# A change to a kernel

A Trainium2 kernel in Tile for eight cores. Each change is traced through the code before it is run; then its result is given, and at the end why.

## The inputs

From the reference program:

~~~python
kernel_name = 'mk_sandwich_d1_jaxref_r8_c62636'
~~~

The reference program's inputs, by name, type and shape, before any split over the cores:

~~~text
L0_attn_x: bfloat16 [16, 512, 128]
L0_attn_W_q: bfloat16 [128, 128]
L0_attn_b_q: bfloat16 [128]
L0_attn_W_k: bfloat16 [128, 128]
L0_attn_b_k: bfloat16 [128]
L0_attn_W_v: bfloat16 [128, 128]
L0_attn_b_v: bfloat16 [128]
L0_attn_W_o: bfloat16 [128, 128]
L0_attn_b_o: bfloat16 [128]
L0_attn_rel_k_table: bfloat16 [5, 8]
L0_attn_rel_v_table: bfloat16 [5, 8]
L0_ffn_router_w: bfloat16 [8, 128]
L0_ffn_router_bias: bfloat16 [8]
L0_ffn_sw1: bfloat16 [128, 256]
L0_ffn_sw3: bfloat16 [128, 256]
L0_ffn_sw2: bfloat16 [256, 128]
L0_ffn_ew1: bfloat16 [8, 128, 128]
L0_ffn_ew2: bfloat16 [8, 128, 128]
~~~

## The kernel

This version passes the check below. Parts that the changes do not touch are left out, as marked.

~~~python
import concourse.bass as bass
from concourse import mybir
FP32 = mybir.dt.float32
BF = mybir.dt.bfloat16
AF = mybir.ActivationFunctionType
ALU = mybir.AluOpType
AX = mybir.AxisListType
H = 16
NE = 8
SCALE = 8.0 ** -0.5
EPS = 1e-5
LIMIT = 70.0
def input_shard_spec():
    return {"L0_attn_x": (("core_a", "core_b", "hbm"), None, None)}
def kernel(tc, ins, outs):
    nc = tc.nc
    out = outs[0]
    g = {k.replace("L0_attn_", "").replace("L0_ffn_", ""): v for k, v in ins.items()}
    from contextlib import ExitStack
    with ExitStack() as st:
        cpool = st.enter_context(tc.sbuf_pool(name="const", bufs=1))
        wk = st.enter_context(tc.sbuf_pool(name="work", bufs=3))
        ppool = st.enter_context(tc.sbuf_pool(name="probs", bufs=12))
        big = st.enter_context(tc.psum_pool(name="big", bufs=4))
        accp = st.enter_context(tc.psum_pool(name="accp", bufs=1))
        misc = st.enter_context(tc.psum_pool(name="misc", bufs=1))
        dpool = st.enter_context(tc.tile_pool(name="dram", bufs=1, space=bass.MemoryType.DRAM))
        def C(shape, dt, name):
            return cpool.tile(shape, dt, name=name)
# ... lines 30 to 38 left out
        def load_x(lo, n):
            t = lo % 4
            nc.sync.dma_start(out=xt[:, lo // 4, 128 * t:128 * (t + n)].rearrange("p (t d) -> p t d", d=128),
                              in_=xv[:, lo // 4, t:t + n, :])
        def xtile(b, t):
            return xt[:, b, 128 * t:128 * t + 128]
# ... lines 45 to 75 left out
        def bias_columns():
            ps_c = misc.tile([128, 32], FP32, name="ps_c", tag="p0")
            nc.tensor.matmul(ps_c[:, 16:26], lhsT=tabx[:].rearrange("p h d -> p (h d)"),
                             rhs=ident[0:10, 0:10], start=True, stop=True)
            nc.tensor.matmul(ps_c[:, 8:11], lhsT=rowb[:], rhs=ident[0:3, 0:3], start=True, stop=True)
            nc.vector.tensor_copy(out=cols[:, 16:26], in_=ps_c[:, 16:26])
            nc.vector.tensor_copy(out=cols[:, 8:11], in_=ps_c[:, 8:11])
            nc.vector.tensor_scalar(out=kb3[:], in0=cols[:, 16:19], scalar1=cols[:, 9:10], scalar2=None, op0=ALU.add)
        def router_columns():
            ps_r = misc.tile([128, NE], FP32, name="ps_r", tag="p0")
            nc.tensor.matmul(ps_r[:], lhsT=rowr[:], rhs=ident[0:NE, 0:NE], start=True, stop=True)
            nc.vector.tensor_copy(out=cols[:, 0:8], in_=ps_r[:])
        rwT, vb3, kd = cols[:, 0:8], C([128, 3], FP32, "vb3"), C([128, 3], FP32, "kd")
        vb = C([128, H, 8], FP32, "vb")
        def late_constants():
            nc.gpsimd.tensor_tensor(out=vb[:], in0=bv_rep[:].rearrange("p (h d) -> p h d", d=8),
                                    in1=rv0_rep[:].unsqueeze(1).to_broadcast([128, H, 8]), op=ALU.add)
# ... lines 93 to 95 left out
        ew1 = C([128, NE, 128], BF, "ew1")
# ... lines 97 to 104 left out
        sel = C([128, NE, 128], BF, "sel")
# ... lines 106 to 111 left out
        def early_constants():
            nc.gpsimd.memset(ones[:], 1.0)
            nc.gpsimd.tensor_copy(out=identf[:], in_=ident[:])
            nc.gpsimd.tensor_copy(out=bones[:], in_=hm[:].unsqueeze(2).to_broadcast([128, H, 8]))
            nc.gpsimd.memset(pnum[:], 0.0)
            nc.gpsimd.affine_select(out=pnum[:, :, 0:8], in_=pnum[:, :, 0:8], pattern=[[-8, H], [-1, 8]],
                                    compare_op=ALU.not_equal, fill=1.0, base=0, channel_multiplier=1)
            nc.gpsimd.memset(pden[:], 0.0)
            nc.gpsimd.tensor_scalar(out=pden[:, :, 8], in0=hm[:], scalar1=0.125, scalar2=0.0, op0=ALU.mult, op1=ALU.add)
        def sel_constant():
            for e in range(NE):
                nc.gpsimd.tensor_copy(out=sel[:, e, :], in_=ident[:, e:e + 1].to_broadcast([128, 128]))
        def later_constants():
            nc.sync.dma_start(out=w["W_o"][:], in_=g["W_o"][:, :])
            nc.sync.dma_start(out=bo_rep[:], in_=g["b_o"][:].partition_broadcast(128))
            xp = g["x"][:, :, :].rearrange("b (u p i) d -> b u p i d", u=2, p=128, i=2)
            for j in range(4):
                nc.sync.dma_start(out=xt2[:, j, :, :], in_=xp[j // 2, j % 2])
            nc.sync.dma_start(out=rb_rep[:], in_=g["router_bias"][:].partition_broadcast(128))
            nc.sync.dma_start(out=sw1[:], in_=g["sw1"][:, :])
            nc.sync.dma_start(out=sw3[:], in_=g["sw3"][:, :])
            nc.sync.dma_start(out=sw2[:], in_=g["sw2"][:, :].rearrange("(c p) d -> p c d", p=128))
            nc.sync.dma_start(out=ew1[:], in_=g["ew1"][:, :, :].rearrange("e p h -> p e h"))
            nc.sync.dma_start(out=ew2[:], in_=g["ew2"][:, :, :].rearrange("e p h -> p e h"))
        def rel_columns():
            nc.vector.tensor_scalar(out=vb3[:], in0=cols[:, 21:24], scalar1=cols[:, 10:11], scalar2=None, op0=ALU.add)
            nc.vector.tensor_scalar(out=kd[:], in0=cols[:, 16:19], scalar1=cols[:, 16:17], scalar2=None,
                                    op0=ALU.subtract)
        def last_constants():
            nc.gpsimd.tensor_scalar(out=bos[:], in0=bo_rep[:], scalar1=1.0 / 128, scalar2=0.0, op0=ALU.mult, op1=ALU.add)
            nc.gpsimd.tensor_scalar(out=rb2[:], in0=rb_rep[:], scalar1=2.0, scalar2=0.0, op0=ALU.mult, op1=ALU.add)
            nc.gpsimd.tensor_scalar(out=sw2h[:], in0=sw2[:], scalar1=0.5, scalar2=0.0, op0=ALU.mult, op1=ALU.add)
        def rstd_of(mv, n, name):
            r = wk.tile([128, n], FP32, name=name + "_r")
            nc.vector.tensor_scalar(out=mv[:, :, 1], in0=mv[:, :, 1], scalar1=EPS, scalar2=None, op0=ALU.add)
            nc.gpsimd.tensor_tensor(out=r[:], in0=mv[:, :, 1], in1=neghalf[:, 0:n], op=ALU.pow)
            return r
        def ln_stats(srcs, name):
            n = len(srcs)
            stt = wk.tile([128, n, 6], FP32, name=name + "_st")
            mv = wk.tile([128, n, 2], FP32, name=name + "_mv")
            for i, s in enumerate(srcs):
                nc.vector.bn_stats(out=stt[:, i, :], in_=s)
            for i in range(n):
                nc.vector.bn_aggr(out=mv[:, i, :], in_=stt[:, i, :])
            return mv, rstd_of(mv, n, name)
        xnT = C([128, 2, 512], BF, "xnT")
        QT = C([128, 2, 512], BF, "QT")
        K0 = C([128, 2, 512], BF, "K0")
        kpad = [C([128, H, 512], BF, f"kpad{b}") for b in range(2)]
        numT = C([128, 2, 512], BF, "numT")
        denT = C([128, 2, 512], BF, "denT")
        def head(b, t0, nt):
# ... lines 165 to 167 left out
            xn = wk.tile([128, nt, 128], BF, name="xn")
# ... lines 169 to 173 left out
            pt = misc.tile([128, nt, 128], BF, name="pt", tag="m")
# ... lines 175 to 178 left out
            pk = misc.tile([128, n], FP32, name="pk", tag="p0")
            nc.tensor.matmul(pk[:], lhsT=w["W_k"][:], rhs=xnT[:, b, lo:lo + n], start=True, stop=True)
            pq = misc.tile([128, n], FP32, name="pq", tag="p1")
# ... lines 182 to 190 left out
            pv = misc.tile([128, n], FP32, name="pv", tag="m")
# ... lines 192 to 194 left out
            def values():
                nc.vector.tensor_tensor(out=vaug[:, 4 * b + t0:4 * b + t0 + nt, :, 0:8],
                                        in0=pv[:].rearrange("p (t h d) -> p t h d", t=nt, d=8),
                                        in1=vb[:].unsqueeze(1).to_broadcast([128, nt, H, 8]), op=ALU.add)
# ... lines 199 to 210 left out
        def diag(b, lo, n):
            l1 = max(lo, 1)
            z = l1 - lo
            T = wk.tile([128, 2, n], BF, name="T")
# ... lines 215 to 221 left out
            pc = misc.tile([128, 2, n], FP32, name="pc", tag="m")
# ... lines 223 to 226 left out
            E = wk.tile([128, 2, n], BF, name="E")
# ... lines 228 to 230 left out
            pv = misc.tile([128, 2, n], FP32, name="pvd", tag="m")
            nc.tensor.matmul(pv[:, 0, :], lhsT=w["W_v"][:], rhs=xnT[:, b, lo:lo + n], start=True, stop=True)
            nc.tensor.matmul(pv[:, 1, z:n], lhsT=w["W_v"][:], rhs=xnT[:, b, l1 - 1:lo + n - 1], start=True, stop=True)
            t1 = wk.tile([128, n], BF, name="t1")
# ... lines 235 to 242 left out
            nc.vector.tensor_tensor(out=denT[:, b, lo:lo + n], in0=E[:, 0, :], in1=E[:, 1, :], op=ALU.add)
        units = [(0, 0, 2), (0, 256, 2), (1, 0, 2), (1, 256, 2)]
        def attn_steps(q0, nt, last=False):
            t0 = q0 // 128
            steps = []
            for gp in range(2):
                h8 = range(8 * gp, 8 * gp + 8)
                if nt == 1:
                    steps += [[(h, kb, q0, 128) for h in h8] for kb in range(t0, -1, -1)]
                    continue
                wide = [[(4 * hg + i, kb, q0, 256) for i in range(4)] for hg in (2 * gp, 2 * gp + 1)
                        for kb in range(t0 + 1)]
                tri = [[(h, t0 + 1, q0 + 128, 128) for h in h8]]
                steps += wide + tri
            if nt == 1:
                steps = [s for kb in range(t0 + 1) for s in (steps[kb], steps[t0 + 1 + kb])]
            if last:
                steps.sort(key=lambda s: -s[0][1])
            return [s[i * len(s) // 2:(i + 1) * len(s) // 2] for s in steps for i in range(2)]
        last_mask = [None]
        def scores(b, step):
            wd = step[0][3]
            S = big.tile([128, 512], FP32, name="S", tag="S")
            rel = step[0][2] - 128 * step[0][1]
            per = 512 // wd
            for i, (h, kb, q0, _) in enumerate(step):
                nc.tensor.matmul(S[:, i * wd:(i + 1) * wd], lhsT=kpad[b][:, h, 128 * kb:128 * kb + 128],
                                 rhs=QT[:, b, q0:q0 + wd], start=True, stop=True, skip_group_check=True)
            P = ppool.tile([128, 512], BF, name="P")
            ex = nc.scalar.activation(out=P[:], in_=S[:], func=AF.Exp, scale=SCALE)
            if rel <= 128:
                cut = min(wd, 129) if rel == 0 else 1
                Pb = P[:].rearrange("p (n w) -> p n w", w=wd)[:, :, 0:cut]
                last_mask[0] = nc.gpsimd.affine_select(out=Pb, in_=Pb, pattern=[[0, per], [1, cut]], compare_op=ALU.is_ge,
                                                       fill=0.0, base=rel - 2, channel_multiplier=-1)
            return P, ex
        def weigh(b, u0, step, P, acc, first):
            wd = step[0][3]
            for i, (h, kb, q0, _) in enumerate(step):
                for o in range(0, wd, 128):
                    nc.tensor.matmul(acc[:, (q0 + o - u0) // 128, h, :], lhsT=P[:, i * wd + o:i * wd + o + 128],
                                     rhs=vaug[:, 4 * b + kb, h, :], start=first, stop=False, skip_group_check=True)
                    first = False
        def finish_acc(b, q0, nt, acc):
            for qt in range(nt):
                q = q0 + 128 * qt
                nc.tensor.matmul(acc[:, qt, :, :], lhsT=numT[:, b, q:q + 128], rhs=pnum[:], start=False,
                                 stop=False, skip_group_check=True)
                nc.tensor.matmul(acc[:, qt, :, :], lhsT=denT[:, b, q:q + 128], rhs=pden[:], start=False,
                                 stop=(qt == nt - 1), skip_group_check=True)
            rc = wk.tile([128, nt, H], FP32, name="rc")
            O = wk.tile([128, nt, H, 8], BF, name="O")
            with tc.high_priority():
                nc.vector.reciprocal(out=rc[:], in_=acc[:, :, :, 8])
                nc.vector.tensor_tensor(out=O[:], in0=acc[:, :, :, 0:8],
                                        in1=rc[:].unsqueeze(3).to_broadcast([128, nt, H, 8]), op=ALU.mult)
            return O
        def transposed(src, nt, tag, dt=BF, idt=None):
            pt = misc.tile([128, nt, 128], dt, name="pt2", tag=tag)
            for i in range(nt):
                nc.tensor.transpose(pt[:, i, :], src[:, i, :], (idt or ident)[:])
            return pt
        def ptag(j):
            return "m" if j >= 3 else f"p{j % 2}"
        def silu(j, f):
            n, tag, xhT = 128 * units[j][2], ptag(j), f["xhT"]
            nt = units[j][2]
            gs = cpool.tile([128, 2, n], BF, name=f"gs{j}")
            cc = 2 // nt
            for c in range(0, 2, cc):
                p1 = misc.tile([128, 2, cc, n], FP32, name="p1", tag=tag)
                for k, ws in enumerate((sw1, sw3)):
                    for d in range(cc):
                        nc.tensor.matmul(p1[:, k, d, :], lhsT=ws[:, 128 * (c + d):128 * (c + d) + 128], rhs=xhT[:],
                                         start=True, stop=True)
                th = wk.tile([128, cc, n], BF, name="th")
                nc.scalar.activation(out=th[:], in_=p1[:, 0, :, :], func=AF.Tanh, scale=0.5)
                uu = wk.tile([128, cc, n], BF, name="uu")
                nc.vector.scalar_tensor_tensor(out=uu[:], in0=th[:], scalar=1.0, in1=p1[:, 0, :, :], op0=ALU.add,
                                               op1=ALU.mult)
                nc.vector.tensor_tensor(out=gs[:, c:c + cc, :], in0=uu[:], in1=p1[:, 1, :, :], op=ALU.mult)
            f["gs"] = gs
        def post(j, O, f, xres=None):
            b, q0, nt = units[j]
            n = 128 * nt
            tag = ptag(j)
            if xres is None:
                xres = xt2[:, j, :, :] if nt == 2 else xtile(b, q0 // 128).unsqueeze(1)
            pt = transposed(O[:].rearrange("p a h d -> p a (h d)"), nt, tag)
            OT = wk.tile([128, n], BF, name="OT")
            nc.vector.tensor_copy(out=OT[:], in_=pt[:].rearrange("p a c -> p (a c)"))
            yield
            pa = misc.tile([128, nt, 128], FP32, name="pa", tag=tag)
            for i in range(nt):
                nc.tensor.matmul(pa[:, i, :], lhsT=OT[:, i::nt], rhs=w["W_o"][:], start=True, stop=False)
                nc.tensor.matmul(pa[:, i, :], lhsT=ones[:], rhs=bos[:], start=False, stop=True)
            mv, r = ln_stats([pa[:, i, :] for i in range(nt)], "lna")
            yield
            x1 = cpool.tile([128, nt, 128], FP32, name=f"x1_{j}")
            for i in range(nt):
                nc.vector.scalar_tensor_tensor(out=x1[:, i, :], in0=pa[:, i, :], scalar=r[:, i:i + 1],
                                               in1=xres[:, i, :], op0=ALU.mult, op1=ALU.add)
            mr = cpool.tile([128, nt], FP32, name=f"mr_{j}")
            for i in range(nt):
                nc.vector.scalar_tensor_tensor(out=mr[:, i:i + 1], in0=mv[:, i, 0:1], scalar=-1.0, in1=r[:, i:i + 1],
                                               op0=ALU.mult, op1=ALU.mult)
            mv2, r2 = ln_stats([x1[:, i, :] for i in range(nt)], "lnb")
            yield
            xf = wk.tile([128, nt, 128], FP32, name="xf")
            for i in range(nt):
                nc.vector.tensor_scalar(out=xf[:, i, :], in0=x1[:, i, :], scalar1=mv2[:, i, 0:1],
                                        scalar2=r2[:, i:i + 1], op0=ALU.subtract, op1=ALU.mult)
            pt = transposed(xf, nt, tag, FP32, identf)
            xfT = wk.tile([128, n], FP32, name="xfT")
            (nc.vector.tensor_copy if j < 3 else nc.scalar.copy)(out=xfT[:], in_=pt[:].rearrange("p a c -> p (a c)"))
            xhT = cpool.tile([128, n], BF, name=f"xhT{j}")
            nc.vector.tensor_copy(out=xhT[:], in_=xfT[:] if j < 3 else pt[:].rearrange("p a c -> p (a c)"))
            yield
            pl = misc.tile([128, nt, NE], FP32, name="pl", tag=tag)
            for i in range(nt):
                nc.tensor.matmul(pl[:, i, :], lhsT=xfT[:, 128 * i:128 * i + 128], rhs=rwT[:], start=True, stop=True)
            t = wk.tile([128, nt, NE], FP32, name="t")
            nc.scalar.activation(out=t[:], in_=pl[:], func=AF.Tanh, scale=0.5)
            ss = wk.tile([128, nt, NE], FP32, name="ss")
            nc.vector.tensor_tensor(out=ss[:], in0=t[:], in1=rb2[:].unsqueeze(1).to_broadcast([128, nt, NE]), op=ALU.add)
            s = wk.tile([128, nt, NE], FP32, name="s")
            nc.vector.tensor_scalar(out=s[:], in0=t[:], scalar1=0.5, scalar2=0.5, op0=ALU.mult, op1=ALU.add)
            m8 = wk.tile([128, nt, 8], FP32, name="m8")
            for i in range(nt):
                nc.vector.max(out=m8[:, i, :], in_=ss[:, i, :])
            den = wk.tile([128, nt], FP32, name="den")
            sm = wk.tile([128, nt, NE], FP32, name="sm")
            for i in range(nt):
                nc.vector.scalar_tensor_tensor(out=sm[:, i, :], in0=ss[:, i, :], scalar=m8[:, i, 1:2], in1=s[:, i, :],
                                               op0=ALU.is_ge, op1=ALU.mult, accum_out=den[:, i:i + 1])
            yield
            alt = wk.tile([128, nt, 2], FP32, name="alt")
            for c, v in enumerate((0.5, 1e30)):
                nc.vector.tensor_scalar(out=alt[:, :, c], in0=den[:], scalar1=1e-9, scalar2=v, op0=ALU.is_le,
                                        op1=ALU.mult)
            de = wk.tile([128, nt], FP32, name="de")
# ... lines 384 to 386 left out
            ma = wk.tile([128, nt, NE], FP32, name="ma")
            cb = comb[j]
            for i in range(nt):
                nc.vector.tensor_scalar(out=ma[:, i, :], in0=ss[:, i, :], scalar1=m8[:, i, 1:2],
                                        scalar2=alt[:, i, 0:1], op0=ALU.is_ge, op1=ALU.mult)
            for i in range(nt):
                nc.vector.scalar_tensor_tensor(out=cb[:, i, 0:NE], in0=sm[:, i, :], scalar=de[:, i:i + 1],
                                               in1=ma[:, i, :], op0=ALU.mult, op1=ALU.add)
            yield
            cT = cpool.tile([128, n], BF, name=f"cT{j}")
            nc.vector.tensor_copy(out=cT[:], in_=transposed(cb, nt, tag)[:].rearrange("p a c -> p (a c)"))
            crep = None
            if j < 3:
                scr = dpool.tile([NE, n], BF, name=f"scr{j}")
                nc.sync.dma_start(out=scr[:], in_=cT[0:NE, :])
                crep = cpool.tile([128, NE, n], BF, name=f"crep{j}")
                nc.sync.dma_start(out=crep[:], in_=scr[:].partition_broadcast(128))
            f.update(x1=x1, mr=mr, xhT=xhT, cT=cT, crep=crep)
            if j < 3:
                yield
                silu(j, f)
        def ffn(j, f, res):
            b, q0, nt = units[j]
            n = 128 * nt
            x1, mr, xhT, cT, crep = [f[k] for k in ("x1", "mr", "xhT", "cT", "crep")]
            tag = ptag(j)
            G = wk.tile([128, NE, n], BF, name="G")
            if "gs" not in f:
                silu(j, f)
                yield
            ne = 512 // n
            for e0 in range(0, NE, ne):
                es = slice(e0, e0 + ne)
                pe = big.tile([128, ne, n], FP32, name="pe", tag="S")
                for e in range(ne):
                    nc.tensor.matmul(pe[:, e, :], lhsT=ew1[:, e0 + e, :], rhs=xhT[:], start=True, stop=True)
                hh = wk.tile([128, ne, n], BF, name="hh")
                nc.scalar.activation(out=hh[:], in_=pe[:], func=AF.Gelu)
                if crep is None:
                    pcb = misc.tile([128, ne, n], FP32, name="pcb", tag=f"p{(e0 // ne) % 2}")
                    for e in range(ne):
                        nc.tensor.matmul(pcb[:, e, :], lhsT=sel[:, e0 + e, :], rhs=cT[:], start=True, stop=True)
                    cbb = pcb
                    if e0 + ne <= NE // 2:
                        cbb = wk.tile([128, ne, n], BF, name="cbb")
                        nc.scalar.copy(out=cbb[:], in_=pcb[:])
                    nc.vector.tensor_tensor(out=G[:, es, :], in0=hh[:], in1=cbb[:], op=ALU.mult)
                else:
                    nc.vector.tensor_tensor(out=G[:, es, :], in0=hh[:], in1=crep[:, es, :], op=ALU.mult)
                if e0 + ne == NE // 2 or e0 + ne == NE:
                    yield
            gs = f["gs"]
            if j < 2:
                py = accp.tile([128, nt, 128], FP32, name="py", tag="acc")
            else:
                py = misc.tile([128, nt, 128], FP32, name="pyl", tag=tag)
            for i in range(nt):
                for c in range(2):
                    nc.tensor.matmul(py[:, i, :], lhsT=gs[:, c, 128 * i:128 * i + 128], rhs=sw2h[:, c, :],
                                     start=(c == 0), stop=False)
                for e in range(NE):
                    nc.tensor.matmul(py[:, i, :], lhsT=G[:, e, 128 * i:128 * i + 128], rhs=ew2[:, e, :],
                                     start=False, stop=(e == NE - 1))
            with tc.high_priority():
                mv, r = ln_stats([py[:, i, :] for i in range(nt)], "lnc")
            yield
            with tc.high_priority():
                k = wk.tile([128, nt], FP32, name="k")
                for i in range(nt):
                    nc.vector.scalar_tensor_tensor(out=k[:, i:i + 1], in0=mv[:, i, 0:1], scalar=r[:, i:i + 1],
                                                   in1=mr[:, i:i + 1], op0=ALU.mult, op1=ALU.subtract, reverse1=True)
                yy = wk.tile([128, nt, 128], FP32, name="yy")
                for i in range(nt):
                    nc.scalar.activation(out=yy[:, i, :], in_=py[:, i, :], func=AF.Identity, scale=r[:, i:i + 1],
                                         bias=k[:, i:i + 1])
                nc.gpsimd.tensor_tensor(out=res[:], in0=yy[:], in1=x1[:], op=ALU.add)
        bnd = C([128, 4], FP32, "bnd")
        prod = C([128, 1], BF, "prod")
        okmin = C([128, 1], BF, "okmin")
        unsafe = C([1, 1], mybir.dt.int32, "unsafe")
        def amax(o, i):
            nc.vector.tensor_reduce(out=o, in_=i, axis=AX.X, op=ALU.max, apply_absolute_value=True)
        def score_bound():
            nc.gpsimd.memset(xt[:, :, 512:516], 0.0)
            mx = C([128, 8], FP32, "mx")
            for i, src in enumerate((QT, K0)):
                for b in range(2):
                    amax(mx[:, 2 * i + b:2 * i + b + 1], src[:, b, :])
                    yield
                nc.vector.tensor_tensor(out=bnd[:, i:i + 1], in0=mx[:, 2 * i:2 * i + 1],
                                        in1=mx[:, 2 * i + 1:2 * i + 2], op=ALU.max)
            amax(bnd[:, 2:3], kd[:, 1:3])
            nc.vector.scalar_tensor_tensor(out=prod[:], in0=bnd[:, 1:2], scalar=bnd[:, 2:3], in1=bnd[:, 0:1],
                                           op0=ALU.add, op1=ALU.mult)
            yield
            pb = misc.tile([128, 1], FP32, name="pb", tag="m")
            nc.tensor.matmul(pb[:], lhsT=bones[:].rearrange("p h d -> p (h d)"), rhs=prod[:], start=True, stop=True)
            nc.vector.tensor_scalar(out=xt[:, 0, 512:513], in0=pb[:], scalar1=SCALE, scalar2=LIMIT, op0=ALU.mult,
                                    op1=ALU.is_le)
            yield
        def gather_inputs(cc):
            cc.remote_dma_broadcast_einops(xall[:], xt[:].rearrange("p b c -> p (b c)"), remote_sem=cc.sems[4],
                                           repeat="R p f -> S p R f")
            yield
        def judge(cc):
            cc.wait_inc(cc.sems[4], 16, acquire=[xall[:]])
            nc.vector.tensor_reduce(out=okmin[:], in_=xall[:, :, 512], axis=AX.X, op=ALU.min)
            pn = misc.tile([1, 1], FP32, name="pn", tag="m")
            nc.tensor.matmul(pn[:], lhsT=okmin[:], rhs=ones[:, 0:1], start=True, stop=True)
            nc.vector.tensor_scalar(out=unsafe[:], in0=pn[:], scalar1=127.5, scalar2=None, op0=ALU.is_lt)
        def true_max_path(sp):
            units.append((0, 0, 1))
            xr = xall[:].rearrange("p r c -> p (r c)")
            band = sp.tile([128, 3, 4, 512], BF, name="band")
            nc.gpsimd.memset(band[:], 0.0)
            for k, (op, fill) in enumerate(((ALU.not_equal, 1.0), (ALU.not_equal, 1.0), (ALU.is_ge, -1e30))):
                nc.gpsimd.affine_select(out=band[:, k], in_=band[:, k], pattern=[[128, 4], [-1, 512]], compare_op=op,
                                        fill=fill, base=-1 if k == 1 else 0, channel_multiplier=1)
            rv = sp.tile([128, 5, 8], BF, name="rv")
            nc.sync.dma_start(out=rv[:], in_=g["rel_v_table"][:, :].partition_broadcast(128))
            dv = sp.tile([128, 2, 8], FP32, name="dv")
            nc.vector.tensor_tensor(out=dv[:], in0=rv[:, 1:3, :], in1=rv[:, 0:1, :].to_broadcast([128, 2, 8]),
                                    op=ALU.subtract)
            kd2 = sp.tile([128, 2], BF, name="kd2")
            nc.vector.tensor_copy(out=kd2[:], in_=kd[:, 1:3])
            with tc.For_i(0, 16) as ib:
                xc = sp.tile([128, 4, 128], BF, name="xc")
                nc.vector.tensor_copy(out=xc[:].rearrange("p t d -> p (t d)"), in_=xr[:, bass.ds(ib * 516, 512)])
                mv, r = ln_stats([xc[:, i, :] for i in range(4)], "ln1")
                xn = sp.tile([128, 4, 128], BF, name="sxn")
                for i in range(4):
                    nc.vector.tensor_scalar(out=xn[:, i, :], in0=xc[:, i, :], scalar1=mv[:, i, 0:1],
                                            scalar2=r[:, i:i + 1], op0=ALU.subtract, op1=ALU.mult)
                xT = sp.tile([128, 512], BF, name="sxT")
                nc.vector.tensor_copy(out=xT[:], in_=transposed(xn, 4, "m")[:].rearrange("p a c -> p (a c)"))
                qk = sp.tile([128, 2, 512], BF, name="qk")
                for i, (wn, bias) in enumerate((("W_q", cols[:, 8:9]), ("W_k", kb3[:, 0:1]))):
                    pq = misc.tile([128, 512], FP32, name="spq", tag="p0")
                    nc.tensor.matmul(pq[:], lhsT=w[wn][:], rhs=xT[:], start=True, stop=True)
                    nc.vector.tensor_scalar(out=qk[:, i, :], in0=pq[:], scalar1=bias, scalar2=None, op0=ALU.add)
                pv = misc.tile([128, 4, 128], FP32, name="spv", tag="m")
                for i in range(4):
                    nc.tensor.matmul(pv[:, i, :], lhsT=xT[:, 128 * i:128 * i + 128], rhs=w["W_v"][:], start=True,
                                     stop=True)
                va = sp.tile([128, 4, 128], BF, name="va")
                nc.vector.tensor_tensor(out=va[:], in0=pv[:], in1=vb[:].rearrange("p h d -> p (h d)").unsqueeze(1)
                                        .to_broadcast([128, 4, 128]), op=ALU.add)
                yout = sp.tile([128, 4, 128], BF, name="yout")
                for qt in range(4):
                    O = sp.tile([128, 1, H, 8], BF, name="sO")
                    for h in range(H):
                        qm = wk.tile([128, 128], BF, name="qm")
                        nc.vector.tensor_scalar(out=qm[:], in0=qk[:, 0, 128 * qt:128 * qt + 128],
                                                scalar1=hm[:, h:h + 1], scalar2=None, op0=ALU.mult)
                        S = big.tile([128, 512], FP32, name="sS", tag="S")
                        nc.tensor.matmul(S[:], lhsT=qm[:], rhs=qk[:, 1, :], start=True, stop=True)
                        pc = misc.tile([128, 2], FP32, name="spc", tag="m")
                        nc.tensor.matmul(pc[:], lhsT=qm[:], rhs=kd2[:], start=True, stop=True)
                        s1 = sp.tile([128, 512], FP32, name="s1")
                        c2 = wk.tile([128, 2], FP32, name="c2")
                        nc.vector.tensor_copy(out=c2[:], in_=pc[:])
                        nc.vector.scalar_tensor_tensor(out=s1[:], in0=band[:, 0, qt, :], scalar=c2[:, 1:2], in1=S[:],
                                                       op0=ALU.mult, op1=ALU.add)
                        nc.vector.scalar_tensor_tensor(out=s1[:], in0=band[:, 1, qt, :], scalar=c2[:, 0:1],
                                                       in1=s1[:], op0=ALU.mult, op1=ALU.add)
                        nc.vector.tensor_tensor(out=s1[:], in0=s1[:], in1=band[:, 2, qt, :], op=ALU.add)
                        m = wk.tile([128, 1], FP32, name="smax")
                        nc.vector.tensor_reduce(out=m[:], in_=s1[:], axis=AX.X, op=ALU.max)
                        nc.vector.tensor_scalar(out=m[:], in0=m[:], scalar1=-SCALE, scalar2=None, op0=ALU.mult)
                        P = sp.tile([128, 4, 128], BF, name="sP")
                        den = wk.tile([128, 1], FP32, name="sden")
                        nc.scalar.activation(out=P[:].rearrange("p a c -> p (a c)"), in_=s1[:], func=AF.Exp,
                                             scale=SCALE, bias=m[:], accum_out=den[:])
                        pe = wk.tile([128, 2], FP32, name="spe")
                        for i in range(2):
                            nc.vector.scalar_tensor_tensor(out=s1[:], in0=P[:].rearrange("p a c -> p (a c)"),
                                                           scalar=1.0, in1=band[:, 1 - i, qt, :], op0=ALU.mult,
                                                           op1=ALU.mult, accum_out=pe[:, i:i + 1])
                        PT = sp.tile([128, 4, 128], BF, name="sPT")
                        nc.vector.tensor_copy(out=PT[:], in_=transposed(P, 4, "p0")[:])
                        pa = accp.tile([128, 8], FP32, name="spa", tag="acc")
                        for kb in range(4):
                            nc.tensor.matmul(pa[:], lhsT=PT[:, kb, :], rhs=va[:, kb, 8 * h:8 * h + 8],
                                             start=(kb == 0), stop=(kb == 3))
                        o1 = wk.tile([128, 8], FP32, name="so1")
                        nc.vector.scalar_tensor_tensor(out=o1[:], in0=dv[:, 0, :], scalar=pe[:, 0:1], in1=pa[:],
                                                       op0=ALU.mult, op1=ALU.add)
                        nc.vector.scalar_tensor_tensor(out=o1[:], in0=dv[:, 1, :], scalar=pe[:, 1:2], in1=o1[:],
# ... lines 575 to 583 left out
        res = [C([128, nt, 128], BF, f"res{j}") for j, (b, q0, nt) in enumerate(units)]
# ... lines 585 to 587 left out
        def zero_kpad1():
            for h in range(H):
                (nc.vector if h < 6 or 8 <= h < 11 else nc.gpsimd).memset(kpad[1][:, h, :], 0.0)
                yield
        def chain(*gens):
            for gen in gens:
                yield from gen
        def urgent(gen, offset=None):
            while True:
                with tc.high_priority(offset):
                    if next(gen, done) is done:
                        return
                yield
        def call(fn):
            fn()
            yield
        def advance(live):
            for e in list(live):
                if next(e[0], done) is done:
                    live.remove(e)
        heads = [head(0, 0, 2), head(0, 2, 2), head(1, 0, 4)]
        nc.gpsimd.memset(dmy[:], 0.0)
        nc.scalar.activation(out=dmy[:], in_=dmy[:], func=AF.Exp)
        zeros = zero_kpad1()
        with tc.manual_schedule(engines={mybir.EngineType.DVE}):
            for _ in range(8):
                next(zeros)
            next(heads[0])
            for _ in range(3):
                next(zeros)
            nc.gpsimd.memset(vaug[:, :, :, 8:9], 1.0)
            for _ in zeros:
                pass
            late_constants()
            next(heads[0])
            bias_columns()
            for _ in range(2):
                next(heads[0])
            next(heads[1])
            for _ in heads[0]:
                pass
            next(heads[1])
            next(heads[1])
        early_constants()
        def zero_combs():
            nc.gpsimd.memset(combs[:], 0.0)
        plan = [(j, s, i == 0, i == len(st) - 1) for j, (b, q0, nt) in enumerate(units)
                for st in [attn_steps(q0, nt, j == 3)] for i, s in enumerate(st)]
        begins = [next(k for k, p in enumerate(plan) if p[0] == j) for j in range(4)]
        def paced(gen):
            while True:
                with tc.issue_after(last_mask[0].ins):
                    if next(gen, done) is done:
                        return
                yield
        extra = [(0, call(later_constants)), (0, urgent(heads[1])),
                 (8, chain(call(rel_columns), diag(0, 0, 256))), (10, heads[2]), (13, call(router_columns)),
                 (11, paced(call(last_constants))), (13, paced(call(zero_combs))), (28, paced(call(sel_constant))),
                 (begins[1] + 10, diag(0, 256, 256)), (begins[2] - 8, diag(1, 0, 256)),
                 (begins[3] - 4, diag(1, 256, 256))]
        LAG = 4
        live, held, acc = [], {}, None
        def share(cc, j):
            cc.remote_dma_broadcast_einops(every[j][:], res[j][:].rearrange("p a d -> p (a d)"),
                                           remote_sem=cc.sems[j], repeat="R p f -> S p R f")
            cc.wait_inc(cc.sems[j], 16, acquire=[every[j][:]])
            yield
        with tc.collective(replica_groups=[list(range(8))], shared_outs=[e[:] for e in every + [xall]],
                           sems=5) as cc:
            for k in range(len(plan) + LAG):
                if k < len(plan):
                    j, step, _, _ = plan[k]
                    held[k] = scores(units[j][0], step)
                if k == len(plan) - 1:
                    le = held[k][1]
                    with tc.issue_after(le.ins):
                        nc.scalar.activation(out=dmy[:], in_=dmy[:], func=AF.Gelu)
                if k >= LAG:
                    j, step, first, last = plan[k - LAG]
                    b, q0, nt = units[j]
                    if first:
                        acc = accp.tile([128, nt, H, 9], FP32, name="acc", tag="acc")
                    weigh(b, q0, step, held.pop(k - LAG)[0], acc, first)
                    if last:
                        live.append((post(j, finish_acc(b, q0, nt, acc), f[j]), 2))
                live += [(gen, 1) for at, gen in extra if at == k]
                if k == 44:
                    live.append((chain(score_bound(), gather_inputs(cc)), 1))
                for e in list(live):
                    if (k % 2 or e[1] == 2) and next(e[0], done) is done:
                        live.remove(e)
            judge(cc)
            with tc.issue_after(le.ins):
                last = [urgent(gen) for gen, _ in live[-1:]]
                live[-1] = (last[0], 1)
                rest = chain(*[chain(ffn(j, f[j], res[j]), share(cc, j)) for j in range(3)])
                while live:
                    advance(live)
                    next(rest, None)
                    next(rest, None)
                live = [(rest, 1), (chain(urgent(ffn(3, f[3], res[3])), share(cc, 3)), 1)]
                while live:
                    advance(live)
        oA = out[:, :, :].rearrange("(r b) (u p i) d -> b u p r (i d)", r=8, u=2, p=128, i=2)
        for j in range(4):
            nc.sync.dma_start(out=oA[j // 2, j % 2], in_=every[j][:])
        flag = nc.values_load(unsafe[:], min_val=0, max_val=1)
        with tc.If(flag != 0):
            with tc.sbuf_pool(name="slow", bufs=1) as sp:
                true_max_path(sp)
~~~

## The check

Each version is built for the chip and then run in the instruction-level simulator with its race detector on. The run must end, and the outputs must be finite and agree with the reference within bounds. A version can fail by a data race, a semaphore race, a deadlock, NaN or inf, wrong values, a read of memory that it has not written, or a refusal by the build. The simulator fills memory that was never written with NaN and refuses most reads of bytes that still belong to an earlier tile. Tile gives a tile its slot at its first write; tiles of one tag take their slots in the order in which the code first writes them, while other ready work may be reordered; a deadlock over slots is found when the kernel is built. The race detector takes semaphore waits and drains, with what follows from them, as order. Queue order serves between TensorE's matmuls and transposes, except in the row-tile case below; on another engine it does not order a compute instruction's write after an earlier compute instruction's read, whatever the distance. It also counts as data races, when nothing orders them, two engines on one PSUM bank and 32-partition quadrant, reads included; two matmuls from different row tiles of one tiling mode into one bank and quadrant; and two Pool instructions in which different Q7 cores both read or both write the same 16 partitions, the cores being counted from each operand's start partition. A wait on an engine's compute instruction covers its earlier compute instructions. Most reads of SBUF or PSUM bytes last written under another tensor's name are refused, padding included.

## Change 1, to the kernel above

~~~diff
--- before.py
+++ after.py
@@ -305,9 +305,10 @@
         def ptag(j):
             return "m" if j >= 3 else f"p{j % 2}"
         def silu(j, f):
-            n, tag, xhT = 128 * units[j][2], ptag(j), f["xhT"]
+            n, tag, xhT = 128 * units[j][2], ("p1" if j == 3 else ptag(j)), f["xhT"]
             nt = units[j][2]
             gs = cpool.tile([128, 2, n], BF, name=f"gs{j}")
+            f["gs"] = gs
             cc = 2 // nt
             for c in range(0, 2, cc):
                 p1 = misc.tile([128, 2, cc, n], FP32, name="p1", tag=tag)
@@ -317,11 +318,12 @@
                                          start=True, stop=True)
                 th = wk.tile([128, cc, n], BF, name="th")
                 nc.scalar.activation(out=th[:], in_=p1[:, 0, :, :], func=AF.Tanh, scale=0.5)
+                yield
                 uu = wk.tile([128, cc, n], BF, name="uu")
                 nc.vector.scalar_tensor_tensor(out=uu[:], in0=th[:], scalar=1.0, in1=p1[:, 0, :, :], op0=ALU.add,
                                                op1=ALU.mult)
                 nc.vector.tensor_tensor(out=gs[:, c:c + cc, :], in0=uu[:], in1=p1[:, 1, :, :], op=ALU.mult)
-            f["gs"] = gs
+                yield
         def post(j, O, f, xres=None):
             b, q0, nt = units[j]
             n = 128 * nt
@@ -329,13 +331,14 @@
             if xres is None:
                 xres = xt2[:, j, :, :] if nt == 2 else xtile(b, q0 // 128).unsqueeze(1)
             pt = transposed(O[:].rearrange("p a h d -> p a (h d)"), nt, tag)
+            yield
             OT = wk.tile([128, n], BF, name="OT")
             nc.vector.tensor_copy(out=OT[:], in_=pt[:].rearrange("p a c -> p (a c)"))
-            yield
             pa = misc.tile([128, nt, 128], FP32, name="pa", tag=tag)
             for i in range(nt):
                 nc.tensor.matmul(pa[:, i, :], lhsT=OT[:, i::nt], rhs=w["W_o"][:], start=True, stop=False)
                 nc.tensor.matmul(pa[:, i, :], lhsT=ones[:], rhs=bos[:], start=False, stop=True)
+            yield
             mv, r = ln_stats([pa[:, i, :] for i in range(nt)], "lna")
             yield
             x1 = cpool.tile([128, nt, 128], FP32, name=f"x1_{j}")
@@ -353,16 +356,18 @@
                 nc.vector.tensor_scalar(out=xf[:, i, :], in0=x1[:, i, :], scalar1=mv2[:, i, 0:1],
                                         scalar2=r2[:, i:i + 1], op0=ALU.subtract, op1=ALU.mult)
             pt = transposed(xf, nt, tag, FP32, identf)
+            yield
             xfT = wk.tile([128, n], FP32, name="xfT")
             (nc.vector.tensor_copy if j < 3 else nc.scalar.copy)(out=xfT[:], in_=pt[:].rearrange("p a c -> p (a c)"))
             xhT = cpool.tile([128, n], BF, name=f"xhT{j}")
             nc.vector.tensor_copy(out=xhT[:], in_=xfT[:] if j < 3 else pt[:].rearrange("p a c -> p (a c)"))
-            yield
+            f.update(xhT=xhT, x1=x1, mr=mr)
             pl = misc.tile([128, nt, NE], FP32, name="pl", tag=tag)
             for i in range(nt):
                 nc.tensor.matmul(pl[:, i, :], lhsT=xfT[:, 128 * i:128 * i + 128], rhs=rwT[:], start=True, stop=True)
             t = wk.tile([128, nt, NE], FP32, name="t")
             nc.scalar.activation(out=t[:], in_=pl[:], func=AF.Tanh, scale=0.5)
+            yield
             ss = wk.tile([128, nt, NE], FP32, name="ss")
             nc.vector.tensor_tensor(out=ss[:], in0=t[:], in1=rb2[:].unsqueeze(1).to_broadcast([128, nt, NE]), op=ALU.add)
             s = wk.tile([128, nt, NE], FP32, name="s")
@@ -392,54 +397,61 @@
             for i in range(nt):
                 nc.vector.scalar_tensor_tensor(out=cb[:, i, 0:NE], in0=sm[:, i, :], scalar=de[:, i:i + 1],
                                                in1=ma[:, i, :], op0=ALU.mult, op1=ALU.add)
+            pt = transposed(cb, nt, tag)
             yield
             cT = cpool.tile([128, n], BF, name=f"cT{j}")
-            nc.vector.tensor_copy(out=cT[:], in_=transposed(cb, nt, tag)[:].rearrange("p a c -> p (a c)"))
+            nc.vector.tensor_copy(out=cT[:], in_=pt[:].rearrange("p a c -> p (a c)"))
             crep = None
             if j < 3:
                 scr = dpool.tile([NE, n], BF, name=f"scr{j}")
                 nc.sync.dma_start(out=scr[:], in_=cT[0:NE, :])
                 crep = cpool.tile([128, NE, n], BF, name=f"crep{j}")
                 nc.sync.dma_start(out=crep[:], in_=scr[:].partition_broadcast(128))
-            f.update(x1=x1, mr=mr, xhT=xhT, cT=cT, crep=crep)
+            f.update(cT=cT, crep=crep)
             if j < 3:
                 yield
-                silu(j, f)
-        def ffn(j, f, res):
-            b, q0, nt = units[j]
-            n = 128 * nt
-            x1, mr, xhT, cT, crep = [f[k] for k in ("x1", "mr", "xhT", "cT", "crep")]
-            tag = ptag(j)
-            G = wk.tile([128, NE, n], BF, name="G")
-            if "gs" not in f:
-                silu(j, f)
-                yield
-            ne = 512 // n
-            for e0 in range(0, NE, ne):
-                es = slice(e0, e0 + ne)
+                yield from silu(j, f)
+        def experts(j, f):
+            nt = units[j][2]
+            n, ne = 128 * nt, 4 // nt
+            f["G"] = cpool.tile([128, NE, n], BF, name=f"G{j}") if j == 3 else wk.tile([128, NE, n], BF, name="G")
+            f["hh"] = []
+            for p in range(NE // ne):
                 pe = big.tile([128, ne, n], FP32, name="pe", tag="S")
                 for e in range(ne):
-                    nc.tensor.matmul(pe[:, e, :], lhsT=ew1[:, e0 + e, :], rhs=xhT[:], start=True, stop=True)
-                hh = wk.tile([128, ne, n], BF, name="hh")
+                    nc.tensor.matmul(pe[:, e, :], lhsT=ew1[:, ne * p + e, :], rhs=f["xhT"][:], start=True, stop=True)
+                hh = (cpool.tile([128, ne, n], BF, name=f"hh{j}_{p}") if j == 3 else
+                      wk.tile([128, ne, n], BF, name="hh"))
                 nc.scalar.activation(out=hh[:], in_=pe[:], func=AF.Gelu)
-                if crep is None:
-                    pcb = misc.tile([128, ne, n], FP32, name="pcb", tag=f"p{(e0 // ne) % 2}")
-                    for e in range(ne):
-                        nc.tensor.matmul(pcb[:, e, :], lhsT=sel[:, e0 + e, :], rhs=cT[:], start=True, stop=True)
-                    cbb = pcb
-                    if e0 + ne <= NE // 2:
-                        cbb = wk.tile([128, ne, n], BF, name="cbb")
-                        nc.scalar.copy(out=cbb[:], in_=pcb[:])
-                    nc.vector.tensor_tensor(out=G[:, es, :], in0=hh[:], in1=cbb[:], op=ALU.mult)
-                else:
-                    nc.vector.tensor_tensor(out=G[:, es, :], in0=hh[:], in1=crep[:, es, :], op=ALU.mult)
-                if e0 + ne == NE // 2 or e0 + ne == NE:
-                    yield
-            gs = f["gs"]
+                f["hh"].append(hh)
+                yield
+        def gate(j, f, p):
+            nt = units[j][2]
+            n, ne = 128 * nt, 4 // nt
+            es = slice(ne * p, ne * p + ne)
+            if f["crep"] is None:
+                src = f["cbb"][p]
+            else:
+                src = f["crep"][:, es, :]
+            nc.vector.tensor_tensor(out=f["G"][:, es, :], in0=f["hh"][p][:], in1=src, op=ALU.mult)
+        def spread_gates(j, f, p):
+            nt = units[j][2]
+            n, ne = 128 * nt, 4 // nt
+            pcb = big.tile([128, ne, n], FP32, name="pcb", tag="S")
+            for e in range(ne):
+                nc.tensor.matmul(pcb[:, e, :], lhsT=sel[:, ne * p + e, :], rhs=f["cT"][:], start=True, stop=True)
+            if p < 2:
+                cbb = wk.tile([128, ne, n], BF, name="cbb")
+                nc.scalar.copy(out=cbb[:], in_=pcb[:])
+                pcb = cbb
+            f.setdefault("cbb", []).append(pcb[:])
+        def finish(j, f, res):
+            nt = units[j][2]
+            x1, mr, gs, G = [f[k] for k in ("x1", "mr", "gs", "G")]
             if j < 2:
                 py = accp.tile([128, nt, 128], FP32, name="py", tag="acc")
             else:
-                py = misc.tile([128, nt, 128], FP32, name="pyl", tag=tag)
+                py = misc.tile([128, nt, 128], FP32, name="pyl", tag=ptag(j))
             for i in range(nt):
                 for c in range(2):
                     nc.tensor.matmul(py[:, i, :], lhsT=gs[:, c, 128 * i:128 * i + 128], rhs=sw2h[:, c, :],
@@ -447,19 +459,28 @@
                 for e in range(NE):
                     nc.tensor.matmul(py[:, i, :], lhsT=G[:, e, 128 * i:128 * i + 128], rhs=ew2[:, e, :],
                                      start=False, stop=(e == NE - 1))
-            with tc.high_priority():
-                mv, r = ln_stats([py[:, i, :] for i in range(nt)], "lnc")
-            yield
-            with tc.high_priority():
-                k = wk.tile([128, nt], FP32, name="k")
-                for i in range(nt):
-                    nc.vector.scalar_tensor_tensor(out=k[:, i:i + 1], in0=mv[:, i, 0:1], scalar=r[:, i:i + 1],
-                                                   in1=mr[:, i:i + 1], op0=ALU.mult, op1=ALU.subtract, reverse1=True)
-                yy = wk.tile([128, nt, 128], FP32, name="yy")
-                for i in range(nt):
-                    nc.scalar.activation(out=yy[:, i, :], in_=py[:, i, :], func=AF.Identity, scale=r[:, i:i + 1],
-                                         bias=k[:, i:i + 1])
-                nc.gpsimd.tensor_tensor(out=res[:], in0=yy[:], in1=x1[:], op=ALU.add)
+            yield
+            mv, r = ln_stats([py[:, i, :] for i in range(nt)], "lnc")
+            yield
+            k = wk.tile([128, nt], FP32, name="k")
+            for i in range(nt):
+                nc.vector.scalar_tensor_tensor(out=k[:, i:i + 1], in0=mv[:, i, 0:1], scalar=r[:, i:i + 1],
+                                               in1=mr[:, i:i + 1], op0=ALU.mult, op1=ALU.subtract, reverse1=True)
+            yy = wk.tile([128, nt, 128], FP32, name="yy")
+            for i in range(nt):
+                nc.scalar.activation(out=yy[:, i, :], in_=py[:, i, :], func=AF.Identity, scale=r[:, i:i + 1],
+                                     bias=k[:, i:i + 1])
+            nc.gpsimd.tensor_tensor(out=res[:], in0=yy[:], in1=x1[:], op=ALU.add)
+        def ffn(j, f, res):
+            ne = 4 // units[j][2]
+            if "gs" not in f:
+                yield from silu(j, f)
+            for p, _ in enumerate(experts(j, f)):
+                yield
+                if f["crep"] is None:
+                    spread_gates(j, f, p)
+                gate(j, f, p)
+            yield from finish(j, f, res)
         bnd = C([128, 4], FP32, "bnd")
         prod = C([128, 1], BF, "prod")
         okmin = C([128, 1], BF, "okmin")
@@ -497,8 +518,8 @@
         def true_max_path(sp):
             units.append((0, 0, 1))
             xr = xall[:].rearrange("p r c -> p (r c)")
-            band = sp.tile([128, 3, 4, 512], BF, name="band")
-            nc.gpsimd.memset(band[:], 0.0)
+            band = kpad[0][:, 0:12, :].rearrange("p (k t) c -> p k t c", k=3)
+            nc.gpsimd.memset(kpad[0][:, 0:12, :], 0.0)
             for k, (op, fill) in enumerate(((ALU.not_equal, 1.0), (ALU.not_equal, 1.0), (ALU.is_ge, -1e30))):
                 nc.gpsimd.affine_select(out=band[:, k], in_=band[:, k], pattern=[[128, 4], [-1, 512]], compare_op=op,
                                         fill=fill, base=-1 if k == 1 else 0, channel_multiplier=1)
@@ -677,17 +698,44 @@
                     if (k % 2 or e[1] == 2) and next(e[0], done) is done:
                         live.remove(e)
             judge(cc)
-            with tc.issue_after(le.ins):
-                last = [urgent(gen) for gen, _ in live[-1:]]
-                live[-1] = (last[0], 1)
-                rest = chain(*[chain(ffn(j, f[j], res[j]), share(cc, j)) for j in range(3)])
-                while live:
-                    advance(live)
-                    next(rest, None)
-                    next(rest, None)
-                live = [(rest, 1), (chain(urgent(ffn(3, f[3], res[3])), share(cc, 3)), 1)]
-                while live:
-                    advance(live)
+            ET = mybir.EngineType
+            with tc.issue_after(le.ins), tc.manual_schedule(engines={ET.PE, ET.DVE, ET.Pool, ET.Activation}):
+                first, lp = live[:-1], live[-1][0]
+                rest = chain(*[gen for gen, _ in first], *[chain(ffn(j, f[j], res[j]), share(cc, j)) for j in range(3)])
+                def others(n):
+                    for _ in range(n):
+                        next(rest, None)
+                fl = f[3]
+                others(2)
+                for n in (3, 3, 3, 2, 2):
+                    next(lp)
+                    others(n)
+                ex, sl = experts(3, fl), silu(3, fl)
+                next(sl)
+                next(ex)
+                next(ex)
+                others(1)
+                next(lp)
+                next(ex)
+                next(ex)
+                next(sl)
+                next(lp)
+                next(sl)
+                others(2)
+                next(lp, None)
+                for p in range(4):
+                    spread_gates(3, fl, p)
+                    if p == 1:
+                        next(sl)
+                        others(1)
+                    gate(3, fl, p)
+                others(2)
+                for _ in finish(3, fl, res[3]):
+                    others(4)
+                for _ in rest:
+                    pass
+                for _ in share(cc, 3):
+                    pass
         oA = out[:, :, :].rearrange("(r b) (u p i) d -> b u p r (i d)", r=8, u=2, p=128, i=2)
         for j in range(4):
             nc.sync.dma_start(out=oA[j // 2, j % 2], in_=every[j][:])
~~~

### Trace

1. Hunks in order.
   - `silu`: a generator; for j == 3 its tag becomes `p1`; `f["gs"]` is set before the writes; a yield follows `th` and another follows each `gs` write.
   - `post`: yields move, so PSUM tiles (`pt`, the `xf` transpose, the `cb` transpose) now stay live across yields; `f.update(xhT, x1, mr)` comes earlier.
   - `ffn` is split into `experts`, `gate`, `spread_gates` and `finish`; `pcb` moves from tags p0/p1 to `big` tag S; `G3` and `hh3_0..3` go into `cpool`.
   - `finish` loses its `high_priority` blocks.
   - `band` becomes a view of `kpad[0]`.
   - The tail runs under `issue_after` and `manual_schedule` for PE, DVE, Pool and Activation, with a handwritten interleaving.

2. Which generators are live at the tail? Units with q0 = 0 give 6 steps, halved to 12; units with q0 = 256 give 14, halved to 28. The plan has 80 entries, with begins 0, 12, 40, 52. `post` objects start at k = 15, 43, 55 and 83. `post(2)` has weight 2, so it advances on every k from 55 to 83, 29 times; it has about 13 yields, `silu` included. `score_bound` plus `gather_inputs` has 7 yields from k = 44 on odd k, about 20 advances. The visible generators are exhausted by then. `live[-1][0]` is `post(3)`, advanced once. Hidden yields of `head` and `diag` cannot be counted; any leftover would be chained first through `first`.

3. Are gates and `gs` present for j < 3? `post(j)` contains `yield from silu(j, f)`, so it ends only when both halves of `gs` are written in program order. `ffn` then finds `"gs" in f` and skips `silu`. Setting the key early exposes no unwritten half here. `crep` is set before the yield that precedes `silu`.

4. Do tiles held over yields before the tail conflict? `post(0)` asks for p0 at k = 15, and so does `heads[2]` (`pk`). `pk` is traced first there, so `pt` waits for `pk`'s release, which does not depend on `pt`. That region has no manual order, so `pk`'s readers may go ahead. `router_columns` writes `ps_r` at k = 13, before `post(0)`. `post(1)` uses p1 and `post(2)` p0, so their overlap is on different banks. No cycle is visible.

5. `judge` sits between `post(3)`'s transposition and its copy. `pt` (tag m, bufs 1) is written at k = 83; then `pn = misc.tile(..., tag="m")` is first written in `judge`; then the first `next(lp)` emits `nc.vector.tensor_copy(out=OT[:], ...)`, which frees `pt`. So `pn` waits for a DVE copy that is traced later. Can that close a loop? `OT` needs only `pt`. In the manual block, the DVE work ahead of it is `gate(0, f, 0)` from `others(2)`, which needs `hh` and `crep`, neither dependent on `pn`. The PE work ahead of `pa` is `pe0` and `pe1` in tag S. `pa` follows `pn` in tag m, and `pn` follows `OT`. `judge` itself lies outside the block, so its `unsafe` write, which reads `pn`, has no printed edge ahead of `OT`. A cycle would need the manual block to be fenced behind all earlier DVE work; nothing printed shows such a fence. This stays a risk.

6. `okmin` waits for remote data. Could `pa` wait on a peer for ever? Each core's `gather_inputs` is traced long before the tail and needs, among others, `bnd`, `pb` and `xt`. Every core sends before it waits, so this costs time but forms no loop.

7. Manual trips, with rest numbered by `next`. For each unit: 1 is pe0; 2 to 4 are gate and the next pe; 5 is gate3 and `py`; 6 is stats; 7 is result and share.
   - Before the loop: 1 and 2. Loop with n = 3, 3, 3, 2, 2: `OT`/`pa`, then 3 to 5; stats of `pa`, then 6 to 8; `x1`/`mr`, then 9 to 11; `xf` transpose, then 12 and 13; `xfT`/`xhT`/`pl`/`t`, then 14 and 15.
   - Tag m in program order: `pa` is last read by `x1`, before the `xf` transpose writes; that is read by `xfT` and `xhT` before `pl`; `pl` is read by `t` before the `cb` transpose; `cT` reads that before `pyl`. Every predecessor's last reader precedes the next writer.
   - Tag acc: unit 3's `acc` is read in `finish_acc`; `py0` is read by `yy` at 7, and `py1` is written at 12. The order holds.

8. Middle trip. `next(sl)` writes p1 for c = 0 and `th`; two `next(ex)`; rest 16; `next(lp)` gives `ss` to `sm`; two more `next(ex)` make four, matching `NE // ne` = 4. `next(sl)` writes `uu` and `gs` c = 0. `next(lp)` writes `cb` and its transpose. `next(sl)` writes p1 for c = 1, whose predecessor's readers `th`, `uu` and `gs` all lie earlier. Rest 17 and 18. `next(lp, None)` sets `cT` and `crep=None`.

9. Last trip. `spread_gates` p = 0..3 takes S slots; each `pe` was consumed by a Gelu already in order, and each `pcb` by a copy or by its own gate. At p = 1, `next(sl)` writes `gs` c = 1, before `finish(3)` reads it. Rest 19 writes `py2` in p0, free since `post(2)`'s `silu`. Rest 20 and 21 complete unit 2; further calls return None. `finish(3)` reads `x1`, `mr`, `gs` and `G`, all set. All four slices `es` of 2 experts fill G's 8.

10. `wk` rotation (bufs 3): only one unit at a time holds `hh` or `G` there, and unit 3 has its own. `k`, `yy` and the `lnc` tiles overlap for at most two units. `cbb` is used twice. None blocks.

11. Space: `G3` is 8·256·2 = 4 KiB, and the four `hh3` are 1 KiB each, 8 KiB in all. `band` removes 3·4·512·2 = 12 KiB from the later pool. With that pool open the total falls by 4 KiB; before it opens there is 8 KiB more but no slow pool. This closes.

12. `band` view: 12 rows of 512 split into [3, 4, 512], written by a memset under `kpad[0]` before any `affine_select`. Scores that read `kpad[0]` are earlier and tracked. The caller of `post(4)` is left out; `ffn(4)` has ne = 4, two parts, both through `cbb`, consistent if its dict is fresh, which `"gs" not in f` needs in the old code too.

13. Legality: the p = 2 and 3 gates take one PSUM input `pcb` and one SBUF input `hh` on VectorE, and the PSUM page's limit of one PSUM tensor input in the Trainium skill is met; `uu` and `gs` likewise have one each. Pool touches only SBUF (`yy`, `x1`). Each matmul output stays in one 2 KiB bank: 2·256·4 bytes is exactly that. The start flags in `pcb` and `p1` open single-matmul groups, and `py` runs its i groups one after another, so no cleared bits hurt a partial sum.

14. Shares: `share(0..2)` and then `share(3)` run in the same order on every core, send before wait, with a semaphore per j. No increment can serve two waits.

15. Weighing: the riskiest new access is `pn` in tag m between `pt` and its `OT` copy. It closes because `OT` depends on `pt` alone and `judge` stands outside the manual block; were the block fenced, a slot deadlock would follow. Everything else runs forward in program order. The forecast is a pass, with deadlock as the main alternative.

Verdict before the run: it passes the check (chance of passing: 70 in 100).

### Result

The version passed the check.

## Why change 1 passed

A near version deadlocked:

~~~text
concourse.bass_interp.DeadlockException: Deadlock detected!
Tile pcb_1937 (needed by I-1938, InstMatmult from kernel.py::442) is waiting for a slot of tag 'p0' of pool 'misc' (bufs=1); all of that tag's slots are held by pyl_1915.
If the tiles on a line above must be live at the same time, raise bufs= for their tag or give some of them another tag.
Core 0, ins I-1939, InstMatmult from kernel.py::442 deadlocked waiting for instruction I-1938, InstMatmult from kernel.py::442 to start in instruction I-1939
Core 0, ins I-1940, InstTensorTensor from kernel.py::436 deadlocked waiting for instruction I-1938, InstMatmult from kernel.py::442 to complete in instruction I-1940
[cut]
~~~

From that version to this one:

~~~diff
--- before.py
+++ after.py
@@ -438,5 +438,5 @@
             nt = units[j][2]
             n, ne = 128 * nt, 4 // nt
-            pcb = misc.tile([128, ne, n], FP32, name="pcb", tag=f"p{p % 2}")
+            pcb = big.tile([128, ne, n], FP32, name="pcb", tag="S")
             for e in range(ne):
                 nc.tensor.matmul(pcb[:, e, :], lhsT=sel[:, ne * p + e, :], rhs=f["cT"][:], start=True, stop=True)
~~~

The place most easily broken is the p = 2 trip of the tail loop. At p == 1, `others(1)` issues unit 2's `py` (`name="pyl"`, tag `p0`, `bufs=1`). Its readers, `ln_stats` and the `yy` activations, come only with the `others(2)` after the loop. Between them stand `spread_gates(3, fl, 2)` and `gate(3, fl, 2)`.

With `tag=f"p{p % 2}"`, p = 2 asks for `p0`. The message says that `p0` is held by `pyl_1915` and that `pcb_1937` waits for it. I-1940, an InstTensorTensor (the gate), waits for matmul I-1938. This is p = 2: of the `pyl` tiles only unit 2's takes `p0`, and the one `pcb` of that tag written after it in the tail block is that of p = 2. The numbers agree: no copy stands between I-1939 and I-1940, and only p < 2 makes `cbb`. The loop closes on DVE: `manual_schedule` includes `ET.DVE`, so the statistics that would help free `pyl` stay behind the gate, which waits for `pcb`, which waits for `pyl`.

In this version `big.tile(..., tag="S")` takes `pcb` out of `p0`. The tag has 4 slots, and the `pe` tiles holding them have their Gelu reads traced before the loop, so nothing later is needed.

The deciding rule comes from the message and the stated slot rule: a one-slot tag must be released before its next tile's first write, and in the near version the release was ordered after that write's own consumer. Tile found the near fault while building, so nothing reached a chip.

The trace in hindsight. Step 9 decided it: it places `pcb` in S, whose `pe` tiles are already consumed, and `py2` in `p0` at rest 19, read at rest 20 and 21. It did not say that `pcb` in `p0` would deadlock; step 15 instead ranked `pn` in tag m as riskiest. The result settles that doubt: `pn` between `pt` and `OT` does not block this build. The recount agrees: 80 plan entries, 13 yields in `post(2)`, 7 rest trips per unit, 20 advances of the bound chain, 8 KiB added against 12 KiB removed. Step 2 rested on unseen yields of `head` and `diag`, step 12 on the left-out caller of `post(4)`, and step 5 on how the manual block is fenced.

To carry over. When a hand-ordered block interleaves two units, list for each one-slot tag every reader of the held tile, on each engine, and check that no instruction ahead of any of these readers in its engine's fixed order waits for the next tile of the same tag.
